# A change to a kernel

A Trainium2 kernel in Tile for eight cores. Each change is traced through the code before it is run; then its result is given, and at the end why.

## The inputs

From the reference program:

~~~python
kernel_name = 'mk_xattn_seq_d2_seqx_r2_f21963'
~~~

The reference program's inputs, by name, type and shape, before any split over the cores:

~~~text
x: bfloat16 [4, 1024, 512]
ctx_1024: bfloat16 [4, 1024, 512]
L0_xattn_Wq: bfloat16 [512, 512]
L0_xattn_bq: bfloat16 [512]
L0_xattn_Wk: bfloat16 [512, 512]
L0_xattn_bk: bfloat16 [512]
L0_xattn_Wv: bfloat16 [512, 512]
L0_xattn_bv: bfloat16 [512]
L0_xattn_Wo: bfloat16 [512, 512]
L0_xattn_bo: bfloat16 [512]
L0_xattn_gamma: bfloat16 [512]
L0_xattn_beta: bfloat16 [512]
L1_xattn_gamma: bfloat16 [512]
L1_xattn_beta: bfloat16 [512]
~~~

## The kernel

This version passes the check below.

~~~python
from concourse import bass, mybir
from concourse.masks import make_identity
from concourse.replica_groups import get_cc_xor_peer_info
BF = mybir.dt.bfloat16
FH = mybir.dt.float16
F32 = mybir.dt.float32
AF = mybir.ActivationFunctionType
ALU = mybir.AluOpType
ET = mybir.EngineType
SCALE = 1.0 / (32.0 ** 0.5)
def input_shard_spec():
    tok = (("core_a", "core_b"), "hbm", None)
    return {"x": tok, "ctx_1024": tok}
def kernel(tc, ins, outs):
    nc = tc.nc
    out = outs[0].rearrange("b s d -> (b s) d")
    out_r = out.rearrange("(r t p) d -> p r t d", r=8, p=128)
    x_in = ins["x"].rearrange("o (t p) d -> p (o t) d", p=128)
    c_in = ins["ctx_1024"].rearrange("o (t p) d -> p (o t) d", p=128)
    W = {k: ins["L0_xattn_W" + k].rearrange("(t p) d -> p t d", p=128) for k in "qkvo"}
    with (
        tc.sbuf_pool(name="cst", bufs=1) as cst,
        tc.sbuf_pool(name="pp", bufs=14) as pp,
        tc.sbuf_pool(name="pq", bufs=4) as pq,
        tc.sbuf_pool(name="wk", bufs=2) as wk,
        tc.psum_pool(name="ps_s", bufs=3) as ps_s,
        tc.psum_pool(name="ps_o", bufs=1) as ps_o,
        tc.psum_pool(name="ps_m", bufs=1) as ps_m,
    ):
        def c(shape, dt, name):
            return cst.tile(shape, dt, name=name)
        xn = c([128, 4, 512], BF, "xn")
        cn = c([128, 4, 512], BF, "cn")
        wn = {k: c([128, 4, 512], BF, "wn" + k) for k in "qkvo"}
        wT = {k: c([128, 4, 512], BF, "wT" + k) for k in "qkvo"}
        xT = c([128, 4, 512], BF, "xT")
        cT = c([128, 4, 512], BF, "cT")
        QT = [c([128, 512], FH, f"QT{i}") for i in range(4)]
        KA = [c([128, 512], FH, f"KA{i}") for i in range(4)]
        KB = [c([128, 512], FH, f"KB{i}") for i in range(4)]
        V0 = c([128, 4 * 528 + 16], BF, "V0")
        V1 = c([128, 4 * 528 + 16], BF, "V1")
        KV0 = c([128, 4, 512], BF, "KV0")
        KV1 = c([128, 4, 512], BF, "KV1")
        ks0 = c([128, 512], F32, "ks0")
        ks1 = c([128, 512], F32, "ks1")
        bqk = c([8, 128], BF, "bqk")
        bT = c([128, 8], F32, "bT")
        rows = {n: c([128, 512], BF, "r_" + n) for n in ("bv", "bo", "g0", "b0", "g1", "b1")}
        xb = c([128, 4, 512], F32, "xb")
        ident = c([128, 128], BF, "ident")
        idh = c([128, 128], FH, "idh")
        ones = c([128, 128], BF, "ones")
        avg = c([128, 128], BF, "avg")
        ek = c([128, 4, 512], F32, "ek")
        khi = c([128, 4, 512], BF, "khi")
        khl = c([128, 2, 512], BF, "khl")
        fin = c([128, 4, 512], BF, "fin")
        gat = [c([128, 7, 512], BF, f"gat{i}") for i in range(4)]
        eps = c([128, 1], F32, "eps")
        mhalf = c([128, 1], F32, "mhalf")
        OT = c([128, 4, 4, 128], FH, "OT")
        coll = tc.collective(replica_groups=[list(range(8))],
                             shared_outs=[k[:] for k in KB] + [V1[:], KV1[:], ks1[:]] + [g[:] for g in gat],
                             sems=10)
        with coll as cc, tc.manual_schedule(engines={ET.PE, ET.Activation, ET.DVE, ET.Pool, ET.SP}):
            s_k0, s_k, s_v, s_kv, s_k2, s_k3 = cc.sems[0:6]
            s_out = cc.sems[6:10]
            sp, ac = nc.sync.dma_start, nc.scalar.dma_start
            sp(out=wn["k"][:, 0:1, :], in_=W["k"][:, 0:1, :])
            ac(out=cn[:, 0:2, :], in_=c_in[:, 0:2, :])
            sp(out=wn["q"][:, 0:1, :], in_=W["q"][:, 0:1, :])
            ac(out=bqk[0:4, :], in_=ins["L0_xattn_bq"].rearrange("(a p) -> a p", p=128))
            ac(out=bqk[4:8, :], in_=ins["L0_xattn_bk"].rearrange("(a p) -> a p", p=128))
            sp(out=xn[:, 0:2, :], in_=x_in[:, 0:2, :])
            sp(out=cn[:, 2:4, :], in_=c_in[:, 2:4, :])
            sp(out=wn["v"][:], in_=W["v"])
            sp(out=xn[:, 2:4, :], in_=x_in[:, 2:4, :])
            sp(out=rows["bv"][:], in_=ins["L0_xattn_bv"][:].partition_broadcast(128))
            sp(out=wn["k"][:, 1:4, :], in_=W["k"][:, 1:4, :])
            sp(out=wn["q"][:, 1:4, :], in_=W["q"][:, 1:4, :])
            sp(out=wn["o"][:], in_=W["o"])
            for n, k in (("bo", "L0_xattn_bo"), ("g0", "L0_xattn_gamma"), ("b0", "L0_xattn_beta"),
                         ("g1", "L1_xattn_gamma"), ("b1", "L1_xattn_beta")):
                sp(out=rows[n][:], in_=ins[k][:].partition_broadcast(128))
            make_identity(nc, ident[:])
            nc.gpsimd.tensor_scalar(out=idh[:], in0=ident[:], scalar1=1.0, scalar2=0.0, op0=ALU.mult, op1=ALU.add)
            nc.gpsimd.memset(ones[:], 1.0)
            nc.gpsimd.memset(avg[:], 1.0 / 128)
            V0v = V0[:, 0:2112].rearrange("p (k h d) -> p k h d", k=4, d=33)
            nc.gpsimd.memset(V0v[:, :, :, 32:33], 1.0)
            nc.gpsimd.memset(V0[:, 2112:2128], 0.0)
            nc.gpsimd.memset(eps[:], 1e-5)
            nc.gpsimd.memset(mhalf[:], -0.5)
            pools = {"s": ps_s, "o": ps_o, "m": ps_m}
            def copy(e, o, i):
                (nc.vector.tensor_copy if e == "v" else nc.scalar.copy)(o, i)
            def trans(dst, src, t0, t1, e, pl="m"):
                n = (t1 - t0) * 128
                p = pools[pl].tile([128, 4, n], BF, name="tr", tag=pl)
                for t in range(t0, t1):
                    for dc in range(4):
                        nc.tensor.transpose(p[:, dc, (t - t0) * 128:(t - t0 + 1) * 128],
                                            src[:, t, dc * 128:(dc + 1) * 128], ident[:])
                copy(e, dst[:, :, t0 * 128:t1 * 128], p[:])
            def projT(dst, w, src, hg, c0, c1, e, pl="m"):
                bcol = hg + (4 if w == "k" else 0)
                p = pools[pl].tile([128, c1 - c0], F32, name="pj", tag=pl)
                for dc in range(4):
                    nc.tensor.matmul(p[:], lhsT=wT[w][:, dc, hg * 128:(hg + 1) * 128],
                                     rhs=src[:, dc, c0:c1], start=dc == 0, stop=dc == 3)
                if e == "v":
                    nc.vector.tensor_scalar(out=dst[hg][:, c0:c1], in0=p[:], scalar1=bT[:, bcol:bcol + 1],
                                            scalar2=None, op0=ALU.add)
                else:
                    nc.scalar.activation(out=dst[hg][:, c0:c1], in_=p[:], func=AF.Identity,
                                         bias=bT[:, bcol:bcol + 1], scale=1.0)
            def projV(kt, pl):
                p = pools[pl].tile([128, 512], F32, name="pv", tag=pl)
                for dc in range(4):
                    nc.tensor.matmul(p[:], lhsT=cT[:, dc, kt * 128:(kt + 1) * 128], rhs=wT["v"][:, dc, :],
                                     start=dc == 0, stop=dc == 3)
                nc.vector.tensor_tensor(out=V0v[:, kt, :, 0:32], in0=p[:].rearrange("p (h d) -> p h d", d=32),
                                        in1=rows["bv"][:].rearrange("p (h d) -> p h d", d=32), op=ALU.add)
            def pair_send(sem, pairs):
                for arm in tc.SwitchCoreId([ET.Pool], n=256):
                    peer = get_cc_xor_peer_info(arm.logical, 1, node_id_4=arm.node_id_4)
                    for dst, src in pairs:
                        cc.remote_dma(dst, src, remote_sem=sem, pid=peer.peer_pid,
                                      routing_id=peer.peer_routing_id, dma_engine_mask=peer.peer_dma_mask)
                cc.wait_inc(sem, 16 * len(pairs), acquire=[d for d, _ in pairs])
            def kv(dc):
                p = ps_m.tile([128, 512], F32, name="pkv", tag="m")
                for kt in range(4):
                    nc.tensor.matmul(p[:], lhsT=khi[:, kt, dc * 128:(dc + 1) * 128], rhs=cn[:, kt, :],
                                     start=kt == 0, stop=kt == 3)
                nc.vector.tensor_copy(KV0[:, dc, :], p[:])
            def ksum():
                p = ps_m.tile([128, 512], F32, name="pks", tag="m")
                for i in range(2):
                    nc.tensor.matmul(p[:], lhsT=ones[:], rhs=khl[:, i, :], start=i == 0, stop=i == 1)
                nc.vector.tensor_copy(ks0[:], p[:])
            def kvsend():
                pair_send(s_kv, [(KV1[:], KV0[:]), (ks1[:], ks0[:])])
            def kvsum():
                nc.vector.tensor_tensor(out=ks0[:], in0=ks0[:], in1=ks1[:], op=ALU.add)
                nc.vector.tensor_tensor(out=KV0[:], in0=KV0[:], in1=KV1[:], op=ALU.add)
            def kphi_e(t0, t1):
                nc.scalar.activation(out=ek[:, t0:t1], in_=cn[:, t0:t1], func=AF.Exp)
            def kphi_r(t0, t1):
                nc.scalar.activation(out=khi[:, t0:t1], in_=cn[:, t0:t1], func=AF.Relu)
            def kphi_b(t):
                g = nc.gpsimd
                nc.vector.scalar_tensor_tensor(out=ek[:, t], in0=ek[:, t], scalar=-1.0, in1=khi[:, t],
                                               op0=ALU.add, op1=ALU.min)
                g.tensor_scalar(out=khi[:, t], in0=ek[:, t], scalar1=1.0, scalar2=0.0, op0=ALU.mult, op1=ALU.add)
                if t:
                    g.tensor_tensor(out=ek[:, 0], in0=ek[:, 0], in1=ek[:, t], op=ALU.add)
            def kphi_c():
                g = nc.gpsimd
                g.tensor_scalar(out=khl[:, 0], in0=ek[:, 0], scalar1=1.0, scalar2=0.0, op0=ALU.mult, op1=ALU.add)
                g.tensor_tensor(out=khl[:, 1], in0=ek[:, 0], in1=khl[:, 0], op=ALU.subtract)
            def xbias():
                for t in range(4):
                    nc.gpsimd.tensor_tensor(out=xb[:, t], in0=xn[:, t], in1=rows["bo"][:], op=ALU.add)
            A, B = 0, 1
            steps = []
            def add(hg, q0, nq, side, kts):
                steps.append((hg, q0, nq, [(side, k) for k in kts]))
            def four(hg, q0):
                for sd in (A, B):
                    add(hg, q0, 256, sd, (0, 1)), add(hg, q0, 256, sd, (2, 3))
            for q0 in (0, 256):
                add(0, q0, 256, A, (0, 1)), add(0, q0, 256, A, (2, 3))
            add(0, 0, 256, B, (0, 1)), add(0, 0, 256, B, (2, 3))
            for hg in (1, 2, 3):
                for sd in (A, B):
                    add(hg, 0, 256, sd, (0, 1)), add(hg, 0, 256, sd, (2, 3))
            for q0 in (256, 384):
                add(0, q0, 128, B, (0, 1, 2, 3))
                for hg in (1, 2, 3):
                    add(hg, q0, 128, A, (0, 1, 2, 3)), add(hg, q0, 128, B, (0, 1, 2, 3))
            NS = len(steps)
            Stile, Ptile = {}, {}
            def emitS(n):
                hg, q0, nq, ks_ = steps[n]
                Stile[n] = [ps_s.tile([128, 2, len(ks_), nq], F32, name="S", tag="s") for _ in range(2)]
                for ki, (side, kt) in enumerate(ks_):
                    K = (KA, KB)[side][hg]
                    for h in range(4):
                        r = h * 32
                        nc.tensor.matmul(Stile[n][h // 2][:, h % 2, ki, :],
                                         lhsT=K[r:r + 32, kt * 128:(kt + 1) * 128],
                                         rhs=QT[hg][r:r + 32, q0:q0 + nq],
                                         start=True, stop=True, tile_position=(r, 0))
            def emitE(n):
                hg, q0, nq, ks_ = steps[n]
                Ptile[n] = []
                for i in range(2):
                    P = (pq if n in (2, 3) else pp).tile([128, 2, len(ks_), nq], BF, name="P")
                    nc.scalar.activation(out=P[:], in_=Stile[n][i][:], func=AF.Exp, scale=SCALE)
                    Ptile[n].append(P)
            Ot = {}
            def emitAV(n, qts, first, last, t0):
                hg, q0, nq, ks_ = steps[n]
                nqt = len(qts)
                if first:
                    Ot[0] = ps_o.tile([128, nqt, 4, 48], F32, name="O", tag="o")
                O = Ot[0]
                st = first
                for h in range(4):
                    for ki, (side, kt) in enumerate(ks_):
                        for i, qt in enumerate(qts):
                            nc.tensor.matmul(O[:, i, h, :],
                                             lhsT=Ptile[n][h // 2][:, h % 2, ki, qt * 128:(qt + 1) * 128],
                                             rhs=(V0, V1)[side][:, (kt * 16 + hg * 4 + h) * 33:(kt * 16 + hg * 4 + h) * 33 + 48],
                                             start=st,
                                             stop=last and ki == len(ks_) - 1, skip_group_check=True)
                            st = False
                if last:
                    rc = wk.tile([128, nqt, 4, 1], F32, name="rc", tag=f"rc{nqt}")
                    On = wk.tile([128, nqt, 4, 32], FH, name="On", tag=f"On{nqt}")
                    nc.vector.reciprocal(rc[:], O[:, :, :, 32:33])
                    nc.vector.tensor_tensor(out=On[:], in0=O[:, :, :, 0:32],
                                            in1=rc[:].broadcast_to([128, nqt, 4, 32]), op=ALU.mult)
                    return (hg, t0, nqt, On)
            def emitOT(a, pl="m"):
                hg, t0, nqt, On = a
                pt = pools[pl].tile([128, nqt, 128], FH, name="pt", tag=pl)
                for qt in range(nqt):
                    nc.tensor.transpose(pt[:, qt, :], On[:, qt].rearrange("p h d -> p (h d)"), idh[:])
                nc.vector.tensor_copy(OT[:, hg, t0:t0 + nqt], pt[:])
            def stats(y, key):
                st = wk.tile([128, 6], F32, name="st")
                mv = wk.tile([128, 2], F32, name="mv")
                rs = wk.tile([128, 1], F32, name="rs")
                nc.vector.bn_stats(st[:], y)
                nc.vector.bn_aggr(mv[:], st[:])
                nc.gpsimd.tensor_tensor(out=rs[:], in0=mv[:, 1:2], in1=eps[:], op=ALU.add)
                nc.gpsimd.tensor_tensor(out=rs[:], in0=rs[:], in1=mhalf[:], op=ALU.pow)
                T[key] = (y, mv, rs)
            def apply(key, o, g, b, pool):
                y, mv, rs = T[key]
                if pool:
                    nb = wk.tile([128, 1], F32, name="nb")
                    nc.gpsimd.tensor_scalar(out=nb[:], in0=mv[:, 0:1], scalar1=rs[:], scalar2=-1.0,
                                            op0=ALU.mult, op1=ALU.mult)
                    nc.gpsimd.tensor_scalar(out=y, in0=y, scalar1=rs[:], scalar2=nb[:], op0=ALU.mult, op1=ALU.add)
                    nc.gpsimd.tensor_tensor(out=y, in0=y, in1=rows[g][:], op=ALU.mult)
                    nc.gpsimd.tensor_tensor(out=o, in0=y, in1=rows[b][:], op=ALU.add)
                else:
                    u = wk.tile([128, 512], F32, name="y", tag="y")
                    nc.vector.scalar_tensor_tensor(out=u[:], in0=y, scalar=mv[:, 0:1], in1=rows[g][:],
                                                   op0=ALU.subtract, op1=ALU.mult)
                    nc.vector.scalar_tensor_tensor(out=o, in0=u[:], scalar=rs[:], in1=rows[b][:],
                                                   op0=ALU.mult, op1=ALU.add)
            T = {}
            def po_mm(p, t, hg, start):
                nc.tensor.matmul(p[:], lhsT=OT[:, hg, t], rhs=wT["o"][:, hg, :], start=start, stop=hg == 3,
                                 skip_group_check=True)
            def po_res(p, t):
                nc.tensor.matmul(p[:], lhsT=avg[:], rhs=rows["bo"][:], start=True, stop=False, skip_group_check=True)
                for dc in range(4):
                    nc.tensor.matmul(p[:, dc * 128:(dc + 1) * 128], lhsT=xT[:, dc, t * 128:(t + 1) * 128],
                                     rhs=ident[:], start=False, stop=False, skip_group_check=True)
            def tA(t):
                p = ps_m.tile([128, 512], F32, name="po", tag="m")
                for hg in range(4):
                    po_mm(p, t, hg, hg == 0)
                y = wk.tile([128, 512], F32, name="y")
                nc.vector.tensor_tensor(out=y[:], in0=p[:], in1=xb[:, t], op=ALU.add)
                stats(y[:], (t, 0))
            def tB(t):
                T[t] = wk.tile([128, 512], F32, name="x1")
                apply((t, 0), T[t][:], "g0", "b0", False)
            def tC(t):
                T[t, "e"] = wk.tile([128, 512], F32, name="eq")
                T[t, "r"] = wk.tile([128, 512], F32, name="rl")
                nc.scalar.activation(out=T[t, "e"][:], in_=T[t][:], func=AF.Exp)
                nc.vector.tensor_scalar(out=T[t, "r"][:], in0=T[t][:], scalar1=0.0, scalar2=None, op0=ALU.max)
            def tD(t, last=False):
                eq, rl = T[t, "e"], T[t, "r"]
                qb = T[t, "q"] = wk.tile([128, 512], BF, name="qb")
                if last:
                    nc.vector.scalar_tensor_tensor(out=qb[:], in0=eq[:], scalar=-1.0, in1=rl[:], op0=ALU.add, op1=ALU.min)
                nc.vector.scalar_tensor_tensor(out=eq[:], in0=eq[:], scalar=-1.0, in1=rl[:], op0=ALU.add, op1=ALU.min)
                if not last:
                    nc.vector.tensor_copy(qb[:], eq[:])
            def tail3(t, pl="m"):
                qb = T[t, "q"]
                px = pools[pl].tile([128, 4, 128], BF, name="px", tag=pl)
                for dc in range(4):
                    nc.tensor.transpose(px[:, dc], qb[:, dc * 128:(dc + 1) * 128], ident[:])
                x1T = wk.tile([128, 4, 128], BF, name="x1T")
                nc.vector.tensor_copy(x1T[:], px[:])
                T[t, "x"] = x1T
            def den(t):
                eq = T[t, "e"]
                z = wk.tile([128, 2], F32, name="z")
                T[t, "z"] = z
                nc.vector.scalar_tensor_tensor(out=eq[:], in0=eq[:], scalar=1.0, in1=ks0[:],
                                               op0=ALU.mult, op1=ALU.mult, accum_out=z[:, 0:1])
                nc.vector.tensor_scalar(out=z[:, 1:2], in0=z[:, 0:1], scalar1=1e-6, scalar2=None, op0=ALU.add)
                nc.vector.reciprocal(z[:, 0:1], z[:, 1:2])
            def pa_mm(t, ol="m"):
                pa = pools[ol].tile([128, 512], F32, name="pa", tag=ol)
                T[t, "p"] = pa
                for dc in range(4):
                    nc.tensor.matmul(pa[:], lhsT=T[t, "x"][:, dc], rhs=KV0[:, dc, :], start=dc == 0, stop=dc == 3)
            def tG(t):
                y2 = wk.tile([128, 512], F32, name="y2", tag="y")
                nc.vector.scalar_tensor_tensor(out=y2[:], in0=T[t, "p"][:], scalar=T[t, "z"][:, 0:1], in1=T[t][:],
                                               op0=ALU.mult, op1=ALU.add)
                stats(y2[:], (t, 1))
            def tH(t, pool):
                apply((t, 1), fin[:, t], "g1", "b1", pool)
            def tail_send(t):
                for arm in tc.SwitchCoreId([ET.Pool, ET.SP], n=256):
                    r = arm.logical % 8
                    if r:
                        peer = get_cc_xor_peer_info(arm.logical, r, node_id_4=arm.node_id_4)
                        cc.remote_dma(gat[t][:, r - 1], fin[:, t], remote_sem=s_out[t], pid=peer.peer_pid,
                                      routing_id=peer.peer_routing_id, dma_engine_mask=peer.peer_dma_mask)
                    else:
                        inc = 0
                        for k in range(1, 8):
                            pr = get_cc_xor_peer_info(arm.logical + k, k, node_id_4=arm.node_id_4)
                            inc += bin(pr.peer_dma_mask).count("1")
                        cc.wait_inc(s_out[t], inc, acquire=[gat[t][:]])
                        nc.sync.dma_start(out=out[t * 128:(t + 1) * 128, :], in_=fin[:, t])
                        nc.sync.dma_start(out=out_r[:, 1:8, t, :], in_=gat[t][:])
            zz = c([128, 512], BF, "zz")
            nc.vector.memset(zz[:], 0.0)
            def warm(k, pl="m"):
                p = pools[pl].tile([128, 512], F32, name="wm", tag=pl)
                for _ in range(k):
                    nc.tensor.matmul(p[:], lhsT=zz[:, 0:128], rhs=zz[:], start=True, stop=True)
            warm(5, "o")
            trans(wT["k"], wn["k"], 0, 1, "v", "m")
            warm(1, "o")
            trans(cT, cn, 0, 2, "v", "s")
            kphi_e(0, 2)
            trans(wT["q"], wn["q"], 0, 1, "a", "o")
            trans(xT, xn, 0, 2, "v", "s")
            pb = ps_m.tile([128, 8], BF, name="pb", tag="m")
            nc.tensor.transpose(pb[:], bqk[:], ident[0:8, 0:8])
            nc.vector.tensor_copy(bT[:], pb[:])
            projT(KA, "k", cT, 0, 0, 256, "v", "s")
            kphi_e(2, 4)
            kphi_r(0, 2)
            projT(QT, "q", xT, 0, 0, 256, "a", "o")
            trans(cT, cn, 2, 4, "v", "s")
            emitS(0)
            kphi_r(2, 4)
            L = lambda f, *a, **k: (lambda: f(*a, **k))
            pend, P3 = [], {}
            def ot(pl="m"):
                for a in pend:
                    emitOT(a, pl)
                pend.clear()
            b2, lo, hi = (0, 1), (0,), (1,)
            order = [(0, [(n, b2) for n in (0, 1, 4, 5)])]
            order += [(0, [(n, b2) for n in range(6 + 4 * i, 10 + 4 * i)]) for i in range(3)]
            for t, qs, base in ((2, lo, 18), (3, hi, 25)):
                order.append((t, [(2, qs), (3, qs), (base, lo)]))
                order += [(t, [(base + 1 + 2 * i, lo), (base + 2 + 2 * i, lo)]) for i in range(3)]
            seq = [(n, qs, i == 0, i == len(g) - 1, t) for t, g in order for i, (n, qs) in enumerate(g)]
            def av():
                r = emitAV(*seq.pop(0))
                if r:
                    pend.append(r)
            def last_po():
                P3[0] = ps_s.tile([128, 512], F32, name="po3", tag="s")
                po_res(P3[0], 3)
                po_mm(P3[0], 3, 0, False)
            def proj(w, hg, pl, c0=0, c1=512):
                if w == "k":
                    return L(projT, KA, "k", cT, hg, c0, c1, "v", pl)
                return L(projT, QT, "q", xT, hg, c0, c1, "v", pl)
            def wtr(w, t0, t1, pl):
                return L(trans, wT[w], wn[w], t0, t1, "v", pl)
            PRE = {
                0: [L(trans, xT, xn, 2, 4, "v", "m"), proj("k", 0, "o", 256, 512),
                    L(pair_send, s_k0, [(KB[0][:], KA[0][:])])],
                1: [proj("q", 0, "m", 256, 512)],
            }
            POST = {
                0: [wtr("v", 0, 2, "o")],
                1: [wtr("v", 2, 4, "o"), wtr("k", 1, 2, "m")],
                2: [L(projV, 0, "o"), wtr("q", 1, 2, "m")],
                3: [proj("k", 1, "o"), L(pair_send, s_k, [(KB[1][:], KA[1][:])]), proj("q", 1, "m", 0, 256)],
                4: [L(projV, 1, "o"), L(projV, 2, "m")],
                5: [L(projV, 3, "o"), L(pair_send, s_v, [(V1[:], V0[:])]), wtr("k", 2, 4, "m")],
                6: [av, proj("k", 2, "m"), av, L(pair_send, s_k2, [(KB[2][:], KA[2][:])])],
                7: [av, wtr("q", 2, 4, "m"), L(xbias)],
                8: [proj("q", 2, "m", 0, 256), av, L(kphi_b, 0)],
                9: [ot, av, av, wtr("o", 0, 2, "m"), L(kphi_b, 1)],
                10: [av, proj("k", 3, "m"), L(pair_send, s_k3, [(KB[3][:], KA[3][:])]), L(kphi_b, 2)],
                11: [av, proj("q", 3, "m", 0, 256), L(kphi_b, 3)],
                12: [ot, av, av, wtr("o", 2, 4, "m"), L(kphi_c)],
                13: [av, L(kv, 0)],
                14: [av, L(kv, 1)],
                15: [ot, av, L(kv, 2)],
                16: [av, proj("q", 1, "m", 256, 512)],
                17: [av, L(kv, 3)],
                18: [av, proj("q", 2, "m", 256, 512), L(ksum), L(kvsend)],
                19: [ot, av, av, av, L(tA, 0)],
                20: [ot, av, proj("q", 3, "m", 256, 512), L(tB, 0)],
                21: [av, L(tA, 1)],
                22: [ot, av, L(kvsum), L(tB, 1), L(tC, 0), L(warm, 1)],
                23: [av, L(tD, 0), L(warm, 2)],
                24: [ot, av, L(tail3, 0), L(den, 0), L(tC, 1)],
                25: [av, L(pa_mm, 0), L(tG, 0), L(tD, 1)],
                26: [ot, av, av, av, L(tA, 2), L(tH, 0, True)],
                27: [ot, av, L(tail3, 1), L(tB, 2), L(den, 1)],
                28: [av, L(pa_mm, 1), L(tG, 1), L(tC, 2), L(tail_send, 0)],
                29: [ot, av, L(warm, 1), L(tD, 2), L(tH, 1, True)],
                30: [av, L(tail3, 2), L(den, 2), L(last_po)],
                31: [ot, av, L(pa_mm, 2), L(tail_send, 1)],
                32: [av],
            }
            for n in range(NS + 1):
                if n < NS:
                    emitE(n)
                for f_ in PRE.get(n, ()):
                    f_()
                if n + 1 < NS:
                    emitS(n + 1)
                for f_ in POST.get(n, ()):
                    f_()
                if n == 31:
                    for hg in (1, 2):
                        po_mm(P3[0], 3, hg, False)
            ot("s")
            assert not seq
            po_mm(P3[0], 3, 3, False)
            stats(P3[0][:], (3, 0))
            tB(3), tC(3)
            tG(2)
            tD(3, True)
            tail3(3, "s")
            tH(2, True)
            tail_send(2)
            den(3)
            pa_mm(3, "s")
            tG(3)
            tH(3, False)
            tail_send(3)
~~~

## The check

Each version is built for the chip and then run in the instruction-level simulator with its race detector on. The run must end, and the outputs must be finite and agree with the reference within bounds. A version can fail by a data race, a semaphore race, a deadlock, NaN or inf, wrong values, a read of memory that it has not written, or a refusal by the build. The simulator fills memory that was never written with NaN and refuses most reads of bytes that still belong to an earlier tile. Tile gives a tile its slot at its first write; tiles of one tag take their slots in the order in which the code first writes them, while other ready work may be reordered; a deadlock over slots is found when the kernel is built. The race detector takes semaphore waits and drains, with what follows from them, as order. Queue order serves between TensorE's matmuls and transposes, except in the row-tile case below; on another engine it does not order a compute instruction's write after an earlier compute instruction's read, whatever the distance. It also counts as data races, when nothing orders them, two engines on one PSUM bank and 32-partition quadrant, reads included; two matmuls from different row tiles of one tiling mode into one bank and quadrant; and two Pool instructions in which different Q7 cores both read or both write the same 16 partitions, the cores being counted from each operand's start partition. A wait on an engine's compute instruction covers its earlier compute instructions. Most reads of SBUF or PSUM bytes last written under another tensor's name are refused, padding included.

## Change 1, to the kernel above

~~~diff
--- before.py
+++ after.py
@@ -20,7 +20,8 @@
     W = {k: ins["L0_xattn_W" + k].rearrange("(t p) d -> p t d", p=128) for k in "qkvo"}
     with (
         tc.sbuf_pool(name="cst", bufs=1) as cst,
-        tc.sbuf_pool(name="pp", bufs=14) as pp,
+        tc.sbuf_pool(name="pp", bufs=12) as pp,
+        tc.sbuf_pool(name="yp", bufs=4) as yp,
         tc.sbuf_pool(name="pq", bufs=4) as pq,
         tc.sbuf_pool(name="wk", bufs=2) as wk,
         tc.psum_pool(name="ps_s", bufs=3) as ps_s,
@@ -41,7 +42,8 @@
         V0 = c([128, 4 * 528 + 16], BF, "V0")
         V1 = c([128, 4 * 528 + 16], BF, "V1")
         KV0 = c([128, 4, 512], BF, "KV0")
-        KV1 = c([128, 4, 512], BF, "KV1")
+        KV1 = c([128, 2, 512], BF, "KV1")
+        KV2 = c([128, 2, 512], BF, "KV2")
         ks0 = c([128, 512], F32, "ks0")
         ks1 = c([128, 512], F32, "ks1")
         bqk = c([8, 128], BF, "bqk")
@@ -61,11 +63,11 @@
         mhalf = c([128, 1], F32, "mhalf")
         OT = c([128, 4, 4, 128], FH, "OT")
         coll = tc.collective(replica_groups=[list(range(8))],
-                             shared_outs=[k[:] for k in KB] + [V1[:], KV1[:], ks1[:]] + [g[:] for g in gat],
-                             sems=10)
+                             shared_outs=[k[:] for k in KB] + [V1[:], KV1[:], KV2[:], ks1[:]] + [g[:] for g in gat],
+                             sems=11)
         with coll as cc, tc.manual_schedule(engines={ET.PE, ET.Activation, ET.DVE, ET.Pool, ET.SP}):
-            s_k0, s_k, s_v, s_kv, s_k2, s_k3 = cc.sems[0:6]
-            s_out = cc.sems[6:10]
+            s_k0, s_k, s_v, s_kv, s_k2, s_k3, s_kvb = cc.sems[0:7]
+            s_out = cc.sems[7:11]
             sp, ac = nc.sync.dma_start, nc.scalar.dma_start
             sp(out=wn["k"][:, 0:1, :], in_=W["k"][:, 0:1, :])
             ac(out=cn[:, 0:2, :], in_=c_in[:, 0:2, :])
@@ -140,11 +142,15 @@
                 for i in range(2):
                     nc.tensor.matmul(p[:], lhsT=ones[:], rhs=khl[:, i, :], start=i == 0, stop=i == 1)
                 nc.vector.tensor_copy(ks0[:], p[:])
-            def kvsend():
-                pair_send(s_kv, [(KV1[:], KV0[:]), (ks1[:], ks0[:])])
-            def kvsum():
-                nc.vector.tensor_tensor(out=ks0[:], in0=ks0[:], in1=ks1[:], op=ALU.add)
-                nc.vector.tensor_tensor(out=KV0[:], in0=KV0[:], in1=KV1[:], op=ALU.add)
+            def kvsend_a():
+                pair_send(s_kv, [(KV1[:, 0:2], KV0[:, 0:2])])
+            def kvsum_a():
+                nc.gpsimd.tensor_tensor(out=KV0[:, 0:2], in0=KV0[:, 0:2], in1=KV1[:, 0:2], op=ALU.add)
+            def kvsend_b():
+                pair_send(s_kvb, [(KV2[:], KV0[:, 2:4]), (ks1[:], ks0[:])])
+            def kvsum_b():
+                nc.gpsimd.tensor_tensor(out=ks0[:], in0=ks0[:], in1=ks1[:], op=ALU.add)
+                nc.gpsimd.tensor_tensor(out=KV0[:, 2:4], in0=KV0[:, 2:4], in1=KV2[:], op=ALU.add)
             def kphi_e(t0, t1):
                 nc.scalar.activation(out=ek[:, t0:t1], in_=cn[:, t0:t1], func=AF.Exp)
             def kphi_r(t0, t1):
@@ -249,7 +255,7 @@
                     nc.gpsimd.tensor_tensor(out=y, in0=y, in1=rows[g][:], op=ALU.mult)
                     nc.gpsimd.tensor_tensor(out=o, in0=y, in1=rows[b][:], op=ALU.add)
                 else:
-                    u = wk.tile([128, 512], F32, name="y", tag="y")
+                    u = yp.tile([128, 512], F32, name="y", tag="y")
                     nc.vector.scalar_tensor_tensor(out=u[:], in0=y, scalar=mv[:, 0:1], in1=rows[g][:],
                                                    op0=ALU.subtract, op1=ALU.mult)
                     nc.vector.scalar_tensor_tensor(out=o, in0=u[:], scalar=rs[:], in1=rows[b][:],
@@ -267,12 +273,12 @@
                 p = ps_m.tile([128, 512], F32, name="po", tag="m")
                 for hg in range(4):
                     po_mm(p, t, hg, hg == 0)
-                y = wk.tile([128, 512], F32, name="y")
+                y = yp.tile([128, 512], F32, name="y", tag="y")
                 nc.vector.tensor_tensor(out=y[:], in0=p[:], in1=xb[:, t], op=ALU.add)
                 stats(y[:], (t, 0))
-            def tB(t):
+            def tB(t, pool=False):
                 T[t] = wk.tile([128, 512], F32, name="x1")
-                apply((t, 0), T[t][:], "g0", "b0", False)
+                apply((t, 0), T[t][:], "g0", "b0", pool)
             def tC(t):
                 T[t, "e"] = wk.tile([128, 512], F32, name="eq")
                 T[t, "r"] = wk.tile([128, 512], F32, name="rl")
@@ -285,7 +291,7 @@
                     nc.vector.scalar_tensor_tensor(out=qb[:], in0=eq[:], scalar=-1.0, in1=rl[:], op0=ALU.add, op1=ALU.min)
                 nc.vector.scalar_tensor_tensor(out=eq[:], in0=eq[:], scalar=-1.0, in1=rl[:], op0=ALU.add, op1=ALU.min)
                 if not last:
-                    nc.vector.tensor_copy(qb[:], eq[:])
+                    nc.gpsimd.tensor_scalar(out=qb[:], in0=eq[:], scalar1=1.0, scalar2=0.0, op0=ALU.mult, op1=ALU.add)
             def tail3(t, pl="m"):
                 qb = T[t, "q"]
                 px = pools[pl].tile([128, 4, 128], BF, name="px", tag=pl)
@@ -308,7 +314,7 @@
                 for dc in range(4):
                     nc.tensor.matmul(pa[:], lhsT=T[t, "x"][:, dc], rhs=KV0[:, dc, :], start=dc == 0, stop=dc == 3)
             def tG(t):
-                y2 = wk.tile([128, 512], F32, name="y2", tag="y")
+                y2 = yp.tile([128, 512], F32, name="y2", tag="y")
                 nc.vector.scalar_tensor_tensor(out=y2[:], in0=T[t, "p"][:], scalar=T[t, "z"][:, 0:1], in1=T[t][:],
                                                op0=ALU.mult, op1=ALU.add)
                 stats(y2[:], (t, 1))
@@ -400,25 +406,26 @@
                 12: [ot, av, av, wtr("o", 2, 4, "m"), L(kphi_c)],
                 13: [av, L(kv, 0)],
                 14: [av, L(kv, 1)],
-                15: [ot, av, L(kv, 2)],
-                16: [av, proj("q", 1, "m", 256, 512)],
-                17: [av, L(kv, 3)],
-                18: [av, proj("q", 2, "m", 256, 512), L(ksum), L(kvsend)],
+                15: [ot, av, L(kv, 2), L(kvsend_a)],
+                16: [av, L(kv, 3), L(kvsum_a)],
+                17: [av, proj("q", 1, "m", 256, 512), L(ksum), L(kvsend_b)],
+                18: [av, proj("q", 2, "m", 256, 512), L(kvsum_b)],
                 19: [ot, av, av, av, L(tA, 0)],
-                20: [ot, av, proj("q", 3, "m", 256, 512), L(tB, 0)],
+                20: [ot, av, proj("q", 3, "m", 256, 512), L(tB, 0, True)],
                 21: [av, L(tA, 1)],
-                22: [ot, av, L(kvsum), L(tB, 1), L(tC, 0), L(warm, 1)],
-                23: [av, L(tD, 0), L(warm, 2)],
-                24: [ot, av, L(tail3, 0), L(den, 0), L(tC, 1)],
-                25: [av, L(pa_mm, 0), L(tG, 0), L(tD, 1)],
-                26: [ot, av, av, av, L(tA, 2), L(tH, 0, True)],
-                27: [ot, av, L(tail3, 1), L(tB, 2), L(den, 1)],
-                28: [av, L(pa_mm, 1), L(tG, 1), L(tC, 2), L(tail_send, 0)],
-                29: [ot, av, L(warm, 1), L(tD, 2), L(tH, 1, True)],
-                30: [av, L(tail3, 2), L(den, 2), L(last_po)],
-                31: [ot, av, L(pa_mm, 2), L(tail_send, 1)],
+                22: [ot, av, L(tB, 1, True), L(warm, 1)],
+                23: [av, L(tC, 0), L(warm, 2)],
+                24: [ot, av, L(tD, 0), L(tC, 1), L(warm, 1)],
+                25: [av, L(tail3, 0), L(den, 0), L(tD, 1)],
+                26: [ot, av, av, av, L(tA, 2)],
+                27: [ot, av, L(pa_mm, 0), L(tG, 0), L(tB, 2), L(den, 1)],
+                28: [av, L(tail3, 1), L(tC, 2), L(tH, 0, True), L(tail_send, 0)],
+                29: [ot, av, L(pa_mm, 1), L(tD, 2), L(tG, 1)],
+                30: [av, L(pa_mm, 2), L(den, 2), L(tH, 1, True), L(tail_send, 1), L(tG, 2)],
+                31: [ot, av, L(last_po), L(tH, 2, True)],
                 32: [av],
             }
+            PRE[30] = [L(tail3, 2)]
             for n in range(NS + 1):
                 if n < NS:
                     emitE(n)
@@ -434,15 +441,48 @@
             ot("s")
             assert not seq
             po_mm(P3[0], 3, 3, False)
+            warm(10, "o")
+            tail_send(2)
             stats(P3[0][:], (3, 0))
-            tB(3), tC(3)
-            tG(2)
-            tD(3, True)
-            tail3(3, "s")
-            tH(2, True)
-            tail_send(2)
+            y, mv, rs = T[3, 0]
+            u = yp.tile([128, 512], F32, name="y", tag="y")
+            x1 = T[3] = wk.tile([128, 512], F32, name="x1")
+            eq = T[3, "e"] = wk.tile([128, 512], F32, name="eq")
+            rl = wk.tile([128, 512], F32, name="rl")
+            qb = wk.tile([128, 512], BF, name="qb")
+            x1T = wk.tile([128, 4, 128], BF, name="x1T")
+            H = [slice(0, 256), slice(256, 512)]
+            nc.vector.scalar_tensor_tensor(out=u[:], in0=y, scalar=mv[:, 0:1], in1=rows["g0"][:],
+                                           op0=ALU.subtract, op1=ALU.mult)
+            for h in H:
+                nc.vector.scalar_tensor_tensor(out=x1[:, h], in0=u[:, h], scalar=rs[:], in1=rows["b0"][:, h],
+                                               op0=ALU.mult, op1=ALU.add)
+            for h in H:
+                nc.scalar.activation(out=eq[:, h], in_=x1[:, h], func=AF.Exp)
+                nc.scalar.activation(out=rl[:, h], in_=x1[:, h], func=AF.Relu)
+            for i, h in enumerate(H):
+                nc.vector.scalar_tensor_tensor(out=qb[:, h], in0=eq[:, h], scalar=-1.0, in1=rl[:, h],
+                                               op0=ALU.add, op1=ALU.min)
+                px = pools["sm"[i]].tile([128, 2, 128], BF, name="px", tag="sm"[i])
+                for dc in range(2):
+                    nc.tensor.transpose(px[:, dc], qb[:, i * 256 + dc * 128:i * 256 + (dc + 1) * 128], ident[:])
+                copy("va"[i], x1T[:, 2 * i:2 * i + 2], px[:])
+            nc.vector.scalar_tensor_tensor(out=eq[:], in0=eq[:], scalar=-1.0, in1=rl[:], op0=ALU.add, op1=ALU.min)
             den(3)
-            pa_mm(3, "s")
-            tG(3)
+            y2 = yp.tile([128, 512], F32, name="y2", tag="y")
+            st2 = wk.tile([128, 2, 6], F32, name="st2")
+            pas = [pools["so"[i]].tile([128, 256], F32, name="pa", tag="so"[i]) for i in range(2)]
+            for i, h in enumerate(H):
+                for dc in range(4):
+                    nc.tensor.matmul(pas[i][:], lhsT=x1T[:, dc], rhs=KV0[:, dc, h], start=dc == 0, stop=dc == 3)
+                nc.vector.scalar_tensor_tensor(out=y2[:, h], in0=pas[i][:], scalar=T[3, "z"][:, 0:1], in1=x1[:, h],
+                                               op0=ALU.mult, op1=ALU.add)
+                nc.vector.bn_stats(st2[:, i], y2[:, h])
+            mv = wk.tile([128, 2], F32, name="mv")
+            rs = wk.tile([128, 1], F32, name="rs")
+            nc.vector.bn_aggr(mv[:], st2[:])
+            nc.gpsimd.tensor_tensor(out=rs[:], in0=mv[:, 1:2], in1=eps[:], op=ALU.add)
+            nc.gpsimd.tensor_tensor(out=rs[:], in0=rs[:], in1=mhalf[:], op=ALU.pow)
+            T[3, 1] = (y2[:], mv, rs)
             tH(3, False)
             tail_send(3)
~~~

### Trace

1. Hunks, in order.
 - Pools: `pp` 14 to 12 slots; new `yp`, 4 slots.
 - `KV1` halved to [128,2,512]; new `KV2` [128,2,512]; both in `shared_outs`; sems 10 to 11, with `s_kvb` at index 6 and `s_out` at 7:11.
 - `kvsend`/`kvsum` split into a and b; sums move from DVE to Pool.
 - Tag "y" moves from `wk` to `yp` in `apply`, `tA` and `tG`.
 - `tB` gains a Pool form; the `qb` copy in `tD` moves to Pool.
 - Entries 15 to 31 reordered; `PRE[30]` holds `tail3(2)`.
 - Ending: `warm(10, "o")`, `tail_send(2)` moved up, tile 3 in two 256-column halves, new tile `st2`.

2. Space, since the total is near the limit. `cst` per partition: 49152 (xn, cn, xT, cT, wn, wT), 12288 (QT, KA, KB), 8512 (V0, V1), 8192 (KV0, KV1, KV2), 4096 (ks), 288 (bqk, bT), 6144 (rows), 8192 (xb), 1024 (four squares), 8192 (ek), 6144 (khi, khl), 4096 (fin), 28672 (gat), 64, 4096 (OT), 1024 (zz): 150176. `pp` 24576, `pq` 8192, `yp` 8192, `wk` about 18496 including 128 for `st2`. The total is 209632. The Trainium skill's SBUF page leaves about 208 KiB after the descriptor scratch. It fits by about 3,200 bytes.

3. Do 12 `pp` slots deadlock? Each step takes two, so six steps are live; steps 2 and 3 use `pq`. The first six are 0, 1, 4, 5, 6, 7. `emitE(8)` needs step 0, whose `av` is in POST 6. E(9) needs step 1 (POST 6), E(10) step 4 (POST 7), E(11) step 5 (POST 8), E(12) and E(13) steps 6 and 7 (POST 9), E(14) step 8 (POST 10), E(19) step 13 (POST 14), E(24) step 18 (POST 19), E(31) step 25 (POST 26). Every freeing `av` precedes its E in program order, so PE never waits at S(n+1) on an E that needs a later `av`. The `av` counts per entry are unchanged and sum to 34, so `assert not seq` holds.

4. The KV exchange. `kv(0)` and `kv(1)` write `KV0[:, 0:2]` at 13 and 14; `kvsend_a` at 15 sends it on `s_kv`, waiting for 16. `kvsum_a` at 16 reads `KV1` after `acquire`. `kv(2)` (15) and `kv(3)` (16) precede `kvsend_b` (17), as does `ksum`, which needs `khl` from 12; it waits for 32 on `s_kvb`. No semaphore is shared. `KV2` matches `KV0[:, 2:4]` in shape.
 Does `kvsum_a` overwrite `KV0[:, 0:2]` while the outgoing DMA still reads it? `wait_inc` counts the peer's arrivals, not local source reads. But `remote_dma` names `KV0` as a source, so Tile records the read and a later writer depends on it, on Pool as on DVE. The body of `remote_dma` is not printed; on the recorded access the write is ordered.

5. Pool operands. The new sums, the `qb` copy and `tB(t, True)` use only SBUF tiles starting at partition 0, so each Q7 core keeps its own 16 partitions. `tA` leaves `y` in `yp`, so Pool never gets PSUM. `tB(2)` stays on DVE, and tile 3, whose `y` is `P3[0][:]` in PSUM, is handled by DVE.

6. `yp` tag "y", four slots, in first-write order: tA0, tA1, tA2, tG0, u of tB2, tG1, tG2, u of tile 3, last y2, u of tH3. The fifth needs tA0, last read in tB0 (20). The sixth needs tA1, tB1 (22). The seventh needs tA2, tB2 (27). The eighth can take the slot of the u of tB2 (27). The ninth can take that of tG0, tH0 (28); the tenth that of tG1, tH1 (30). All releases are earlier.

7. `wk`, two slots each. x1: T[2] at 27 follows `tG(0)`, written before `L(tB, 2)`; T[3] follows tG1 (29). eq: tC2 (28) follows den0 (25); tile 3 follows den1 (27). qb2 (29) follows tail3(0) (25). x1T of tile 2 (PRE 30) follows pa_mm(0) (27); tile 3 follows pa_mm(1) (29). z2 (30) follows tG0. mv/rs order is (0,0),(1,0),(2,0),(0,1),(1,1),(2,1),(3,0), last: (1,1) at 29 needs tB2 at 27; (2,1) at 30 needs tH0 at 28; (3,0) needs tH1; the last needs tH2 at 31. All come first.

8. PSUM tag "m", one slot. At 29: `ot`, then pa(1), read by `tG(1)`; PRE 30 writes px(2) afterwards, whose `qb` comes from `tD(2)` at 29; DVE copies it; pa(2) follows and `tG(2)` reads it; `ot` at 31 follows. `tail3(2)` stands before `emitS(31)` on PE: can it close a cycle? qb2 needs DVE, then Pool, and earlier ACT work `tC(2)` at 28; none needs S(31). On core 0 the `s_out` waits need only other cores' sends, which do not need core 0's tail.
 In the 28 to 29 stretch, E(29) sits behind the exp of `tC(2)`, which needs `tB(2)` and the rs from 26; those need no S beyond 28. No cycle.

9. Ending. `po3` takes an "s" slot at 31 after E(31); `ot("s")` takes another; px half 0 is "s", half 1 is "m". `warm(10, "o")` follows the reads of the last O. `pas[0]` is "s", `pas[1]` is "o". DVE reads `pas[0]` while PE writes `pas[1]` in another bank, and ACT copies px half 1 from "m" alone, so no bank is shared. Indices: qb columns i*256+dc*128 fill `x1T[:, 2*i:2*i+2]`, giving dc 0..3 against `KV0[:, dc, h]`.
 `eq` is updated after both qb halves, then den(3) reads it with the summed `ks0`. `st2[:, i]` holds two equal 256-wide chunks, so the aggregate is right; both are written before `bn_aggr`. Whether `bn_aggr` takes [128,2,6], the Trainium skill does not say; two chunks of six are its natural input.
 Rebinding `y`, `mv`, `rs`, `eq`, `rl`, `qb` and `u` in `kernel` does not touch the helpers, which assign their own.

10. `tail_send(2)` precedes tile 3 and follows `tH(2, True)` at 31, which writes `fin[:, 2]`; tH(2) needs tG(2) at 30. Tile 2 is complete when sent.

11. Weighing: no slot cycle, bank clash, shared semaphore or unwritten read was found. The riskiest access is the Pool write to `KV0[:, 0:2]` after its send; the source named in `cc.remote_dma(dst, src, ...)` together with `cc.wait_inc(sem, 16 * len(pairs), ...)` closes it as far as printed. The forecast is a pass, with residual doubt over the unseen collective helpers and `bn_aggr`.

Verdict before the run: it passes the check (chance of passing: 80 in 100).

### Result

The version passed the check.

## Why change 1 passed

A near version deadlocked:

~~~text
concourse.bass_interp.DeadlockException: Deadlock detected!
Tile x1_3650 (needed by I-3653, InstTensorScalarPtr from kernel.py::261) is waiting for a slot of tag 'x1' (without tag= or offset=, a tile's tag is its name) of pool 'wk' (bufs=2); all of that tag's slots are held by x1_3259, x1_3363.
Tile px_3709 (needed by I-3710, InstMatmult from kernel.py::299) is waiting for a slot of tag 'm' of pool 'ps_m' (bufs=1); all of that tag's slots are held by pa_3645.
If the tiles on a line above must be live at the same time, raise bufs= for their tag or give some of them another tag.
[cut]
~~~

From that version to this one:

~~~diff
--- before.py
+++ after.py
@@ -419,5 +419,5 @@
                 25: [av, L(tail3, 0), L(den, 0), L(tD, 1)],
                 26: [ot, av, av, av, L(tA, 2)],
-                27: [ot, av, L(pa_mm, 0), L(tB, 2), L(den, 1), L(tG, 0)],
+                27: [ot, av, L(pa_mm, 0), L(tG, 0), L(tB, 2), L(den, 1)],
                 28: [av, L(tail3, 1), L(tC, 2), L(tH, 0, True), L(tail_send, 0)],
                 29: [ot, av, L(pa_mm, 1), L(tD, 2), L(tG, 1)],
~~~

The place most easily broken is entry 27, over the two slots of `wk` tag "x1". `tB(0)` and `tB(1)` fill both. `tB(2)` must write a third x1, and the first is freed only after `tG(0)`, which reads `T[t]` as `in1` on DVE. The line `27: [ot, av, L(pa_mm, 0), L(tG, 0), L(tB, 2), L(den, 1)]` puts that last reader ahead of the new writer on the same engine, in the manually scheduled order of the code.

The near version had `L(tB, 2), L(den, 1), L(tG, 0)`. DVE then stood at the x1 write of `tB(2)`, and `tG(0)`, which would free the slot, stood behind it. The message fits: x1_3650 waits, with the slots held by x1_3259 and x1_3363, which are tiles 0 and 1, since only `tB(0)` and `tB(1)` write an x1 before it. It also shows px_3709 waiting for tag 'm', held by pa_3645. That is `tail3(1)`, the next user of the tag, waiting for the pa of `pa_mm(0)`, whose reader is the same blocked `tG(0)`.

The deciding rule comes from the code and the message: where a slot's last reader and the write that needs that slot stand on one engine in the manually scheduled order, and no other slot of the tag is free, the reader must precede the write. The near version was refused while building, so nothing reached a chip. The pass is a simulator pass and settles nothing about the chip.

The trace in hindsight. The forecast was right. Step 7 decided it: "T[2] at 27 follows `tG(0)`, written before `L(tB, 2)`", exactly the order the near version lacked.

Step 4 is false in "waiting for 16" and "it waits for 32 on s_kvb". The `cc.wait_inc` call only declares those counts and holds no engine; later accesses to `KV1`, or to `KV2` and `ks1`, wait for them. That the sums read arrived data still stands, since they read those acquired buffers. Step 11 is wrong to let `cc.wait_inc` help to close the Pool write to `KV0[:, 0:2]`: its count is of the peer's arrivals, as step 4 itself says, so that order rests on the recorded read of the source alone.

The space sum of 209632, the 34 `av` calls and the slot orders recount correctly. Step 4 rested on the unprinted `remote_dma` body for the source read, and step 9 on a guess about `bn_aggr` with [128,2,6]. The pass settles both for the checker only.

To carry over. When a manually scheduled software pipeline is reordered, check for each tag that the last reader of the tile being replaced stands before the new tile's first write on that engine. Here two x1 slots served three tiles in flight, so `tG(0)` had to precede `tB(2)`.
